# A change to a kernel

A Trainium2 kernel in raw Bass. Each change is traced through the code before it is run; then its result is given, and at the end why.

## The inputs

The reference program's inputs, by name, type and shape:

~~~text
x: float32 [6250, 256]
src: int32 [106250]
dst: int32 [106250]
edge_attr_16: float32 [106250, 16]
edge_attr_4: float32 [106250, 4]
edge_attr_64: float32 [106250, 64]
L0_gnn_W_up0: float32 [64, 64]
L0_gnn_W_up1: float32 [64, 64]
L0_gnn_M1: float32 [16, 64]
L0_gnn_M2: float32 [64, 64]
L0_gnn_M3: float32 [64, 64]
L0_gnn_M4: float32 [64, 256]
L0_gnn_W_lin0: float32 [64, 64]
L0_gnn_W_lin1: float32 [64, 64]
L0_gnn_Wsc0: float32 [64, 64]
L0_gnn_Wsc1: float32 [64, 64]
L0_gnn_Wc0: float32 [64, 5]
L0_gnn_Wc1: float32 [64, 4]
L0_gnn_WB0: float32 [64, 64]
L0_gnn_WB1: float32 [64, 64]
L0_gnn_gamma0: float32 [64]
L0_gnn_beta0: float32 [64]
L0_gnn_gamma1: float32 [64]
L1_gnn_W_src: float32 [256, 256]
L1_gnn_gamma: float32 [256]
L1_gnn_beta: float32 [256]
L2_gnn_W: float32 [256, 256]
L2_gnn_W_e: float32 [64, 256]
L2_gnn_att_src: float32 [8, 32]
L2_gnn_att_dst: float32 [8, 32]
L2_gnn_att_edge: float32 [8, 32]
L2_gnn_bias: float32 [256]
L2_gnn_gamma: float32 [256]
L2_gnn_beta: float32 [256]
L3_gnn_W: float32 [256, 256]
L3_gnn_att_src: float32 [8, 32]
L3_gnn_att_dst: float32 [8, 32]
L3_gnn_bias: float32 [256]
L3_gnn_gamma: float32 [256]
L3_gnn_beta: float32 [256]
~~~

## The kernel

This version passes the check below. Parts that the changes do not touch are left out, as marked.

~~~python
from contextlib import ExitStack
import numpy as np
import concourse.bass as bass
from concourse import mybir
F32 = mybir.dt.float32
BF16 = mybir.dt.bfloat16
I32 = mybir.dt.int32
ALU = mybir.AluOpType
ACT = mybir.ActivationFunctionType
AX = mybir.AxisListType
DVE = mybir.EngineType.DVE
PE = mybir.EngineType.PE
ds = bass.ds
P = 128
N, E, D = 6250, 106250, 256
# ... lines 16 to 24 left out
C = 64
H, CH = 8, 32
HW = CH + 1
TW = H * HW
# ... lines 29 to 34 left out
U = 16
NB = ST // U
U2 = 10
# ... lines 38 to 44 left out
    def inc(self, ins, by=1):
# ... lines 46 to 96 left out
def later(i):
    return not isinstance(i, int) or i > 0
# ... lines 99 to 107 left out
def prepare(nc, k):
# ... lines 109 to 112 left out
    with es:
        S = {n: s["prep_" + n] for n in names + ["gd", "gr", "g0", "g1"]}
        def sb(name, shape, dt=F32):
            return es.enter_context(nc.sbuf_tensor("prep_" + name, shape, dt))
# ... lines 117 to 144 left out
        use = sb("use", [P, Z])
# ... lines 146 to 154 left out
        row = sb("row", [1, SP_])
# ... lines 156 to 167 left out
        def _(sp):
# ... lines 169 to 176 left out
            sp.dma_start(k.dst_tab[FT - 1:FT, P + 1:P + 2], k.dst[FT * P:FT * P + 1].unsqueeze(0)).then_inc(S["pd"], 16)
            sp.dma_start(k.src_tab[FT:ET, 0:LE], k.src[FT * P:E].unsqueeze(0)).then_inc(S["pd"], 16)
            sp.dma_start(k.dst_tab[FT:ET, 1:LE + 1], k.dst[FT * P:E].unsqueeze(0)).then_inc(S["pd"], 16)
# ... lines 180 to 184 left out
            for tab, ap, n in ((k.rbf_tab, k.rbf, 16), (k.sh_tab, k.sh, 4)):
# ... lines 186 to 188 left out
                sp.dma_start(tab[FT:ET, 0:LE * n], ap[FT * P:E, :].rearrange("e f -> (e f)").unsqueeze(0)
# ... lines 190 to 284 left out
        def _(v):
# ... lines 286 to 289 left out
            def each(t, n, m):
                return t.unsqueeze(n).broadcast_to(m)
# ... lines 292 to 315 left out
            step(nc.vector.tensor_tensor(big[:, :, 1:NT], dstf[:, :, 1:2].broadcast_to([P, Z, NT - 1]),
# ... lines 317 to 376 left out
            step(nc.vector.tensor_tensor(big2[:, 1:NT], lastp[:, :].broadcast_to([NB, NT - 1]), thr[0:NB, 1:NT], ALU.is_ge))
# ... lines 378 to 417 left out
def project(nc, k, tag, load_weights, weight_loads, outputs, width, split=False, att=None, self_score=False):
    names = ["w", "h", "tr", "ht", "mm", "o", "sum", "fold", "st0", "st1", "kp", "sc"]
    es, s = scope(nc, [tag + n for n in names])
    with es:
        S = {n: s[tag + n] for n in names}
        def sb(name, shape, dt=F32):
            return es.enter_context(nc.sbuf_tensor(tag + name, shape, dt))
        KP = 2 * H
        ow = TW + KP if att else width
# ... lines 427 to 435 left out
        psT = es.enter_context(nc.psum_tensor(tag + "psT", [P, 2, 512], F32))
# ... lines 437 to 489 left out
        def _(pe):
# ... lines 491 to 493 left out
            def turn(t, b):
                pe.wait_ge(S["h"], t + 1)
                reach(pe, S["ht"], t - 1)
                for q in range(2):
                    ins = nc.tensor.transpose(psT[:, b, q * P:(q + 1) * P], h[:, b, q * P:(q + 1) * P], k.ident[:, :])
# ... lines 499 to 516 left out
        def _(v):
            if att:
                v.wait_ge(S["w"], 16 * (weight_loads + 2))
                def of_heads(q):
                    return w[:, q, 0:TW].rearrange("p (h c) -> p h c", c=HW)
                for q in range(2):
                    for a in range(2):
                        nc.vector.tensor_tensor(prod[:, q, a, :].rearrange("p (h c) -> p h c", c=CH),
                                                of_heads(q)[:, :, 0:CH],
                                                vec[:, a, :].rearrange("p (h c) -> p h c", c=CH),
                                                ALU.mult).then_inc(S["sum"], 1)
                v.wait_ge(S["sum"], 4)
                for q in range(2):
                    def total(out, a):
                        nc.vector.tensor_reduce(out, prod[:, q, a, :].rearrange("p (h c) -> p h c", c=CH),
                                                AX.X, ALU.add).then_inc(S["fold"], 1)
                    total(of_heads(q)[:, :, CH], 0)
                    total(w[:, q, TW:TW + H], 1)
                    total(w[:, q, TW + H:TW + 2 * H], 0)
            def copy(t, b):
                v.wait_ge(S["tr"], t + 1)
                reach(v, S["mm"], t - 1)
                nc.vector.tensor_copy(hT[:, b, :, :].rearrange("p q c -> p (q c)"),
                                      psT[:, b, 0:2 * P]).then_inc(S["ht"], 1)
            def keep(t, b):
                v.wait_ge(S["o"], t + 1)
                nc.vector.tensor_copy(kept[:, t, :], o[:, b, TW:TW + KP]).then_inc(S["kp"], 1)
# ... lines 544 to 564 left out
def aggregate(nc, k, tag, w_e, att_edge):
    names = ["idx0", "idx1", "sel", "off", "mm", "acc", "cl", "go", "deg", "w", "wz", "v", "lf0", "lf1", "ft", "fe", "em", "ev", "es0",
             "es1"]
    es, s = scope(nc, [tag + n for n in names], [(tag + n, k.gathered.pop()) for n in ("gat0", "gat1")])
    with es:
        S = {n: s[tag + n] for n in names + ["gat0", "gat1"]}
        def sb(name, shape, dt=F32):
            return es.enter_context(nc.sbuf_tensor(tag + name, shape, dt))
        W = D + 1
        idx = [sb(f"idx{b}", [P, U2], I32) for b in range(2)]
        rows = [sb(f"rows{b}", [P, U2, W]) for b in range(2)]
        sel = [sb(f"sel{b}", [P, U2, P]) for b in range(2)]
        psA = es.enter_context(nc.psum_tensor(tag + "psA", [P, 4, 512], F32))
# ... lines 578 to 598 left out
        per = 16 * U2
        @block.sync
        def _(sp):
# ... lines 602 to 604 left out
            def load(t, b, i, left):
                if later(i):
                    sp.wait_ge(r_sem[b], i * per)
                sp.dma_start(idx[b][:, :], k.src_of[:, ds(t * U2, U2)]).then_inc(i_sem[b], 16)
                if left and later(i):
# ... lines 610 to 616 left out
        def _(g):
            def gather(t, b, i):
                g.wait_ge(i_sem[b], i * 16 + 16)
                if later(i):
                    g.wait_ge(S["mm"], (t - 1) * U2)
                g.sem_inc(S["go"], 1)
                for u in range(U2):
                    g.indirect_dma_start(rows[b][:, u, 0:D], None, k.table,
# ... lines 625 to 628 left out
        def _(pe):
# ... lines 630 to 644 left out
            def multiply(t, b, i, left):
# ... lines 646 to 649 left out
                for u in range(U2):
                    if later(i) or b * U2 + u >= 4:
                        pe.wait_ge(S["acc"], t * U2 + (u - 3))
                    nc.tensor.matmul(psA[:, (b * U2 + u) % 4, 0:W], sel[b][:, u, :], rows[b][:, u, :], start=True,
# ... lines 654 to 660 left out
        def _(a):
            def leave(t, b, i, left):
# ... lines 663 to 671 left out
                if later(i):
                    a.wait_ge(e_sem[b], i * 16)
                for m, (n0, n1) in enumerate(parts):
                    ins = nc.scalar.activation(res[:, b, n0:n1, :].rearrange("p n e -> p (n e)"),
                                               psS[:, m, 0:(n1 - n0) * P], ACT.Copy)
                ins.then_inc(S["ev"], 1)
                a.wait_ge(S["ev"], t + 1)
                n = EU if left == EU else 2
                a.dma_start(k.edge_tab[ds(t * EU, n), :].rearrange("(n r) (h e) -> (r h) n e", r=2, h=H),
                            res[:, b, 0:n // 2, :]).then_inc(e_sem[b], 16)
            def one_hot(t, b, i):
                if later(i):
                    a.wait_ge(S["mm"], (t - 1) * U2)
                for u in range(U2):
                    ins = nc.scalar.activation(sel[b][:, u, :], k.iota[:, :], ACT.Abs, bias=k.dst_in[:, ds(t * U2 + u, 1)],
                                               scale=-1.0)
                ins.then_inc(S["off"], 1)
                a.wait_ge(S["off"], t + 1)
                nc.scalar.activation(sel[b][:, :, :], sel[b][:, :, :], ACT.Relu, bias=k.ones[:, 0:1], scale=-1.0
                                     ).then_inc(S["sel"], 1)
            def body(t, b, i, left):
                one_hot(t, b, i)
                leave(t, b, i, left)
            eras(a, body)
            a.wait_ge(e_sem[0], 16 * 42)
            a.wait_ge(e_sem[1], 16 * 42)
        @block.vector
        def _(v):
            for b in range(2):
                nc.vector.memset(rows[b][:, :, D:], 1.0).then_inc(S["cl"], 1)
            nc.vector.memset(k.acc[:, :, :], 0.0).then_inc(S["cl"], 1)
            nc.vector.memset(V[:, :], 0.0).then_inc(S["wz"], 1)
            v.wait_ge(S["w"], 48)
            nc.vector.tensor_tensor(we[:, :], we[:, :], av[:, :], ALU.mult).then_inc(S["wz"], 1)
            v.wait_ge(S["wz"], 2)
            nc.vector.tensor_reduce(fold[:, :], we[:, :].rearrange("p (h c) -> p h c", c=CH), AX.X, ALU.add
                                    ).then_inc(S["v"], 1)
            v.wait_ge(S["v"], 1)
            for o in (0, 1):
                nc.vector.tensor_copy(V[o * C:(o + 1) * C, o * H:(o + 1) * H], fold[o * C:(o + 1) * C, :]
                                      ).then_inc(S["v"], 1)
            def add(t, b, i):
                _, at = nc.values_load_multi_w_load_instructions(
                    k.node_tile[0:1, ds(t * U2, U2)], engines=[DVE], min_val=0, max_val=NT - 1,
                    skip_runtime_bounds_check_because="made in prepare() from counts of at most NT - 1")
                for u in range(U2):
                    v.wait_ge(S["mm"], t * U2 + (u + 1))
                    if u == 0 and isinstance(t, int) and t == 0:
                        v.wait_ge(S["cl"], 3)
                    else:
                        v.wait_ge(S["acc"], t * U2 + u)
                    to = wide(k.acc[:, ds(at[u], 1), :])
                    nc.vector.tensor_tensor(to, to, psA[:, (b * U2 + u) % 4, 0:W], ALU.add).then_inc(S["acc"], 1)
            pairs(v, NB2, add)
            v.wait_ge(S["acc"], ST)
            nc.vector.tensor_copy(k.deg[:, :], k.acc[:, :, D]).then_inc(S["deg"], 1)
            v.wait_ge(S["deg"], 1)
def convolve(nc, k, tag):
    names = ["idx0", "idx1", "lw0", "lw1", "w", "wf", "sel", "sk", "msg", "mm", "acc",
             "rt", "rx", "m1", "a1", "m2", "a2", "m3", "a3", "tp", "cl", "go"]
    es, s = scope(nc, [tag + n for n in names], [(tag + "gat0", k.gathered.pop()), (tag + "gat1", k.gathered.pop())])
    QB = U2 // 2
    A, B = 3 * P, 2 * P
    with es:
        S = {n: s[tag + n] for n in names + ["gat0", "gat1"]}
        def sb(name, shape, dt=F32):
            return es.enter_context(nc.sbuf_tensor(tag + name, shape, dt))
        def pt(name, shape):
            return es.enter_context(nc.psum_tensor(tag + name, shape, F32))
        idx = [sb(f"idx{b}", [P, U2], I32) for b in range(2)]
        rbf = [sb(f"rbf{b}", [P, U2, 16]) for b in range(2)]
        sh = [sb(f"sh{b}", [P, U2, 4]) for b in range(2)]
        rows = [sb(f"rows{b}", [P, U2, D]) for b in range(2)]
        sel = [sb(f"sel{b}", [P, U2, P]) for b in range(2)]
        m1 = sb("m1", [32, 128])
        m2 = sb("m2", [128, 128])
        m3 = sb("m3", [128, 128])
        m4 = sb("m4", [128, D])
        rT = sb("rT", [32, A + B])
        r1 = sb("r1", [128, A + B])
        r2 = sb("r2", [128, A + B])
        r3 = [sb(f"r3{b}", [128, A + B]) for b in range(2)]
        selk = sb("selk", [P, 2, 2, 4, P])
        prod = sb("prod", [P, 2, 2, 8, C])
        psM = pt("psM", [128, 2, 512])
        psT = pt("psT", [P, 2, 2, 512])
        psA = pt("psA", [P, 2, 512])
        block = es.enter_context(nc.Block())
        g_sem, i_sem, l_sem = [S["gat0"], S["gat1"]], [S["idx0"], S["idx1"]], [S["lw0"], S["lw1"]]
        @block.sync
        def _(sp):
            sp.wait_ge(S["wf"], 3)
            for o in (0, 1):
                for w, src, n in ((m1, k.w["M1"], 16), (m2, k.w["M2"], C), (m3, k.w["M3"], C)):
                    sp.dma_start(w[o * n:(o + 1) * n, o * C:(o + 1) * C], src).then_inc(S["w"], 16)
                sp.dma_start(m4[o * C:(o + 1) * C, :], k.w["M4"]).then_inc(S["w"], 16)
            def load(t, b, i):
                if later(i):
                    sp.wait_ge(g_sem[b], i * (16 * U2))
                sp.dma_start(idx[b][:, :], k.src_of[:, ds(t * U2, U2)]).then_inc(i_sem[b], 16)
                if later(i):
                    sp.wait_ge(S["sk"], (t - 1) * QB)
                    sp.wait_ge(S["rt"], t - 1)
                sp.dma_start(rbf[b][:, :, :], k.rbf_steps[ds(t * U2, U2), :].rearrange("t (e f) -> e t f", f=16)
                             ).then_inc(l_sem[b], 16)
                sp.dma_start(sh[b][:, :, :], k.sh_steps[ds(t * U2, U2), :].rearrange("t (e f) -> e t f", f=4)
                             ).then_inc(l_sem[b], 16)
            pairs(sp, NB2, load)
        @block.gpsimd
        def _(g):
            for w in (m1, m2, m3):
                g.memset(w[:, :], 0.0).then_inc(S["wf"], 1)
            def gather(t, b, i):
                g.wait_ge(i_sem[b], i * 16 + 16)
                if later(i):
                    g.wait_ge(S["msg"], (t - 1) * QB)
                g.sem_inc(S["go"], 1)
                for u in range(U2):
                    g.indirect_dma_start(rows[b][:, u, :], None, k.table,
                                         bass.IndirectOffsetOnAxis(ap=idx[b][:, u:u + 1], axis=0)
                                         ).then_inc(g_sem[b], 16)
            pairs(g, NB2, gather)
        @block.scalar
        def _(a):
            def leave(n, out, src, act, free, freed):
                if free is not None:
                    a.wait_ge(S[free], freed)
                nc.scalar.activation(out[:, 0:A], src[:, 0, 0:A], act)
                nc.scalar.activation(out[:, A:A + B], src[:, 1, 0:B], act).then_inc(S[n], 1)
            def stage(q, t, b, i):
                first = isinstance(t, int) and t == 0
                if q == 0:
                    a.wait_ge(S["rt"], t + 1)
                    leave("rx", rT, psM[0:32], ACT.Copy, None if first else "m1", t)
                if q == 1:
                    a.wait_ge(S["m1"], t + 1)
                    leave("a1", r1, psM, ACT.Silu, None if first else "m2", t)
                if q == 2:
                    a.wait_ge(S["m2"], t + 1)
                    leave("a2", r2, psM, ACT.Silu, None if first else "m3", t)
                if q == 3:
                    a.wait_ge(S["m3"], t + 1)
                    leave("a3", r3[b], psM, ACT.Silu, "tp" if later(i) else None, (t - 1) * QB)
            def scale(t, b, i, q):
                if q == 0:
                    a.wait_ge(S["sel"], t + 1)
                    a.wait_ge(l_sem[b], i * 32 + 32)
                if later(i) or b * QB + q >= 2:
                    a.wait_ge(S["mm"], t * U2 + (2 * q - 2))
                par = (b * QB + q) % 2
                for u in range(2):
                    for y in range(4):
                        ins = nc.scalar.activation(selk[:, par, u, y, :], sel[b][:, 2 * q + u, :], ACT.Copy,
                                                   scale=sh[b][:, 2 * q + u, y:y + 1])
                ins.then_inc(S["sk"], 1)
            for q in range(4):
                stage(q, 0, 0, 0)
            scale(0, 0, 0, 0)
            def body(t, b, i, more):
                for q in range(QB):
                    if more and q < 4:
                        stage(q, t + 1, 1 - b, i + b)
                    if q < QB - 1:
                        scale(t, b, i, q + 1)
                    elif more:
                        scale(t + 1, 1 - b, i + b, 0)
            ends(a, NB2, body)
        @block.tensor
        def _(pe):
            pe.wait_ge(S["w"], 16 * 8)
            pe.wait_ge(S["wf"], 4)
            def stage(q, t, b, i):
                first = isinstance(t, int) and t == 0
                if q == 0:
                    pe.wait_ge(l_sem[b], i * 32 + 32)
                    if not first:
                        pe.wait_ge(S["a3"], t)
                    for n in range(QB):
                        ins = nc.tensor.transpose(psM[0:32, n // 3, (n % 3) * P:(n % 3 + 1) * P],
                                                  rbf[b][:, 2 * n:2 * n + 2, :].rearrange("p u f -> p (u f)"),
                                                  k.ident[0:P, 0:P])
                    ins.then_inc(S["rt"], 1)
                else:
                    w, r, before, out = {1: (m1, rT, "rx", "m1"), 2: (m2, r1, "a1", "m2"),
                                         3: (m3, r2, "a2", "m3")}[q] if 1 <= q <= 3 else (None,) * 4
                    if w is None:
                        return
                    pe.wait_ge(S[before], t + 1)
                    nc.tensor.matmul(psM[:, 0, 0:A], w[:, :], r[:, 0:A], start=True, stop=True)
                    nc.tensor.matmul(psM[:, 1, 0:B], w[:, :], r[:, A:A + B], start=True,
                                     stop=True).then_inc(S[out], 1)
            def last_layer(t, b, i, q):
                if q == 0:
                    pe.wait_ge(S["a3"], t + 1)
                if later(i) or b * QB + q >= 2:
                    pe.wait_ge(S["msg"], t * QB + (q - 1))
                for u in range(2):
                    half = slice(u * C, u * C + C)
                    ins = nc.tensor.matmul(psT[:, (b * QB + q) % 2, u, 0:D], r3[b][half, q * P:(q + 1) * P],
                                           m4[half, :], start=True, stop=True)
                ins.then_inc(S["tp"], 1)
            def multiply(t, b, i, q):
                pe.wait_ge(S["msg"], t * QB + (q + 1))
                pe.wait_ge(S["sk"], t * QB + (q + 1))
                par = (b * QB + q) % 2
                for u in range(2):
                    if later(i) or b * U2 + 2 * q + u >= 2:
                        pe.wait_ge(S["acc"], t * U2 + (2 * q + u - 1))
                    out = psA[:, u, 0:D]
                    pr = prod[:, par, u, :, :]
                    nc.tensor.matmul(out, selk[:, par, u, 0, :], pr[:, 0:4, :].rearrange("p k c -> p (k c)"),
                                     start=True, stop=False)
                    for x in range(3):
                        ins = nc.tensor.matmul(out.rearrange("p (k c) -> p k c", k=4)[:, 0:x + 2:x + 1, :],
                                               selk[:, par, u, 1 + x, :], pr[:, 4 + x:8:3 - x, :],
                                               start=False, stop=(x == 2))
                    ins.then_inc(S["mm"], 1)
            for q in range(4):
                stage(q, 0, 0, 0)
            last_layer(0, 0, 0, 0)
            def body(t, b, i, more):
                for q in range(QB):
                    if more:
                        stage(q, t + 1, 1 - b, i + b)
                    if q < QB - 1:
                        last_layer(t, b, i, q + 1)
                    elif more:
                        last_layer(t + 1, 1 - b, i + b, 0)
                    multiply(t, b, i, q)
            ends(pe, NB2, body)
        @block.vector
        def _(v):
            nc.vector.memset(k.acc[:, :, 0:D], 0.0).then_inc(S["cl"], 1)
            v.wait_ge(S["w"], 16 * 8)
            inv3 = float(1.0 / np.sqrt(np.float32(3.0)))
            nc.vector.tensor_scalar(m4[:, 3 * C:], m4[:, 3 * C:], inv3, None, ALU.mult).then_inc(S["wf"], 1)
            def select(t, b, i):
                if later(i):
                    v.wait_ge(S["sk"], (t - 1) * QB)
                nc.vector.tensor_tensor(sel[b][:, :, :], k.iota[:, :].unsqueeze(1).broadcast_to([P, U2, P]),
                                        k.dst_in[:, ds(t * U2, U2)].unsqueeze(2).broadcast_to([P, U2, P]),
                                        ALU.is_equal).then_inc(S["sel"], 1)
            def products(t, b, i, q):
                if q == 0:
                    v.wait_ge(g_sem[b], i * (16 * U2) + 16 * U2)
                v.wait_ge(S["tp"], t * QB + (q + 1))
                if later(i) or b * QB + q >= 2:
                    v.wait_ge(S["mm"], t * U2 + (2 * q - 2))
                par = (b * QB + q) % 2
                x = rows[b][:, 2 * q:2 * q + 2, :].rearrange("p u (k c) -> p u k c", c=C)
                tp = psT[:, par, :, 0:D].rearrange("p u (k c) -> p u k c", c=C)
                nc.vector.tensor_tensor(prod[:, par, :, 0:8:7, :], tp[:, :, 0:2, :],
                                        x[:, :, 0:1, :].broadcast_to([P, 2, 2, C]), ALU.mult)
                for u in range(2):
                    ins = nc.vector.tensor_tensor(
                        prod[:, par, u, 1:7, :].rearrange("p (k x) c -> p k x c", k=2),
                        tp[:, u, 2:4, :].unsqueeze(2).broadcast_to([P, 2, 3, C]),
                        x[:, u, 1:4, :].unsqueeze(1).broadcast_to([P, 2, 3, C]), ALU.mult)
                ins.then_inc(S["msg"], 1)
            def add(t, b, i, q, at):
                for u in range(2):
                    n = 2 * q + u
                    v.wait_ge(S["mm"], t * U2 + (n + 1))
                    if isinstance(t, int) and t * U2 + n == 0:
                        v.wait_ge(S["cl"], 1)
                    else:
                        v.wait_ge(S["acc"], t * U2 + n)
                    to = wide(k.acc[:, ds(at[n], 1), 0:D])
                    nc.vector.tensor_tensor(to, to, psA[:, u, 0:D], ALU.add).then_inc(S["acc"], 1)
            select(0, 0, 0)
            products(0, 0, 0, 0)
            def body(t, b, i, more):
                _, at = nc.values_load_multi_w_load_instructions(
                    k.node_tile[0:1, ds(t * U2, U2)], engines=[DVE], min_val=0, max_val=NT - 1,
                    skip_runtime_bounds_check_because="made in prepare() from counts of at most NT - 1")
                for q in range(QB):
                    if q == 2 and more:
                        select(t + 1, 1 - b, i + b)
                    if q < QB - 1:
                        products(t, b, i, q + 1)
                    elif more:
                        products(t + 1, 1 - b, i + b, 0)
                    add(t, b, i, q, at)
            ends(v, NB2, body)
            v.wait_ge(S["acc"], ST)
def contract(nc, k, tag):
    names = ["w", "wz", "cp", "skip0", "skip1", "tr", "at", "lin", "a", "sq", "v", "c", "b0", "b1", "out", "o"]
    es, s = scope(nc, [tag + n for n in names])
    with es:
        S = {n: s[tag + n] for n in names}
        def sb(name, shape):
            return es.enter_context(nc.sbuf_tensor(tag + name, shape, F32))
        skip = [sb(f"skip{b}", [P, D]) for b in range(2)]
        wl = sb("wl", [128, 4, C])
        wb = sb("wb", [C, 2, C])
        c0 = sb("c0", [C, 5])
        c1 = sb("c1", [C, 4])
        sums = sb("sums", [P, 2, D])
        aT = sb("aT", [128, 2, 2, P])
        A = sb("A", [C, 2, 4, P])
        sq = sb("sq", [C, 2, 3, P])
        vv = sb("vv", [C, 2, P])
        q0 = sb("q0", [C, P])
        q1 = sb("q1", [C, P])
        B = sb("B", [C, 2, 4, P])
        psT = es.enter_context(nc.psum_tensor(tag + "psT", [128, 2, 512], F32))
        psL = es.enter_context(nc.psum_tensor(tag + "psL", [C, 2, 512], F32))
        psO = es.enter_context(nc.psum_tensor(tag + "psO", [P, 2, 512], F32))
        block = es.enter_context(nc.Block())
        skips = [S["skip0"], S["skip1"]]
        @block.gpsimd
        def _(g):
            g.memset(wl[:, :, :], 0.0).then_inc(S["wz"], 1)
            def stage(t, b, i):
                reach(g, S["tr"], t - 1)
                g.tensor_copy(sums[:, b, :], k.acc[:, t, 0:D]
                              ).then_inc(S["cp"], 1)
            for t in range(NT):
                stage(t, t % 2, t // 2)
        @block.sync
        def _(sp):
            sp.wait_ge(S["wz"], 1)
            for n in range(4):
                half = slice(n % 2 * C, n % 2 * C + C)
                sp.dma_start(wl[half, n, :], k.w["W_lin1" if n else "W_lin0"]).then_inc(S["w"], 16)
            for n in range(2):
                sp.dma_start(wb[:, n, :], k.w[f"WB{n}"]).then_inc(S["w"], 16)
            sp.dma_start(c0[:, :], k.w["Wc0"]).then_inc(S["w"], 16)
            sp.dma_start(c1[:, :], k.w["Wc1"]).then_inc(S["w"], 16)
            def load(t, b, i):
                reach(sp, S["o"], t - 1)
                sp.dma_start(skip[b][:, :], k.skip[t * P:(t + 1) * P, :]).then_inc(skips[b], 16)
            for t in range(NT):
                load(t, t % 2, t // 2)
        @block.tensor
        def _(pe):
            pe.wait_ge(S["w"], 16 * 8)
            def maps(t, b, i):
                reach(pe, S["at"], t - 1)
                pe.wait_ge(S["cp"], t + 1)
                for q in range(2):
                    ins = nc.tensor.transpose(psT[:, b, q * P:(q + 1) * P], sums[:, b, q * 128:(q + 1) * 128],
                                              k.ident[0:P, 0:P])
                ins.then_inc(S["tr"], 1)
                pe.wait_ge(S["at"], t + 1)
                reach(pe, S["sq"], t - 1)
                for n in range(4):
                    ins = nc.tensor.matmul(psL[:, b, n * P:(n + 1) * P], wl[:, n, :], aT[:, b, n // 2, :],
                                           start=True, stop=True)
                ins.then_inc(S["lin"], 1)
            def out(t, b, i):
# ... lines 1023 to 1034 left out
        def _(a):
            def leave(t, b, i):
                a.wait_ge(S["tr"], t + 1)
                reach(a, S["lin"], t - 1)
                nc.scalar.activation(aT[:, b, :, :].rearrange("p q c -> p (q c)"), psT[:, b, 0:2 * P],
# ... lines 1040 to 1049 left out
        def _(v):
# ... lines 1051 to 1055 left out
            def polynomials(t, b, i):
# ... lines 1057 to 1073 left out
                stt(B[:, b, 1:4, :], q1[:, :].unsqueeze(1).broadcast_to([C, 3, P]), c1[:, 0:1], a1,
# ... lines 1075 to 1077 left out
            def finish(t, b, i):
                v.wait_ge(S["out"], t + 1)
                v.wait_ge(skips[b], i * 16 + 16)
                nc.vector.tensor_tensor(k.acc[:, t, 0:D], psO[:, b, 0:D],
# ... lines 1082 to 1088 left out
def batch_norm(nc, k, tag, gammas, betas, vectors):
    names = ["row", "deg", "h", "y", "sum", "m", "d", "sq", "sum2", "r", "sd", "t", "u", "x"]
    es, s = scope(nc, [tag + n for n in names])
    with es:
        S = {n: s[tag + n] for n in names}
        def sb(name, shape):
            return es.enter_context(nc.sbuf_tensor(tag + name, shape, F32))
# ... lines 1096 to 1106 left out
        def group(t):
            return k.acc[:, t * G:(t + 1) * G, 0:D]
        def row(t):
            return k.acc[:, t, 0:D]
        def each(vector):
            return vector.unsqueeze(1).broadcast_to([P, G, vector.shape[1]])
# ... lines 1113 to 1161 left out
        def _(v):
# ... lines 1163 to 1185 left out
            def center(t, b, i):
                out = k.acc[:, t * G:(t + 1) * G, 0:wd]
# ... lines 1188 to 1191 left out
            if vectors:
# ... lines 1193 to 1196 left out
                nc.vector.tensor_scalar(scale[:, C:D].rearrange("p (x c) -> p x c", x=3),
                                        std[:, 0:C].unsqueeze(1).broadcast_to([P, 3, C]),
# ... lines 1199 to 1230 left out
def gat(nc, k, tag, edge, own):
    names = ["ix0", "ix1", "ix2", "ln0", "ln1", "ln2", "hd0", "hd1", "hd2", "ae0", "ae1", "ae2", "bc",
             "init", "oh", "sp", "z", "zt", "loc", "tb", "tr", "lev", "arg", "cc", "cp", "cs", "al", "A", "rs", "d", "dt", "w",
             "msg", "sel", "mm", "acc", "c", "v", "mx", "go"]
    es, s = scope(nc, [tag + n for n in names], [(tag + f"ga{b}", k.gathered.pop()) for b in range(3)])
    with es:
        S = {n: s[tag + n] for n in names + ["ga0", "ga1", "ga2"]}
        RW = TW + (H if own else 0)
        K = U + 1
        HU = H * U
        def sb(name, shape, dt=F32):
            return es.enter_context(nc.sbuf_tensor(tag + name, shape, dt))
        def pt(name, shape):
            return es.enter_context(nc.psum_tensor(tag + name, shape, F32))
        idx = [sb(f"idx{b}", [P, U], I32) for b in range(3)]
        rows = [sb(f"rows{b}", [P, U, RW]) for b in range(3)]
# ... lines 1247 to 1263 left out
        of = sb("of", [1, H, K])
# ... lines 1265 to 1272 left out
        psE = pt("psE", [P, 512])
        psT = pt("psT", [HU, 512])
        psC = pt("psC", [P, 512])
        psA = pt("psA", [P, 4, 512])
# ... lines 1277 to 1279 left out
        pen, pref, suf = slice(0, P), slice(P + 1, 2 * P + 1), slice(2 * P + 1, 3 * P + 1)
        nextp, last = slice(1, P + 1), slice(3 * P + 1, LW)
        @block.sync
        def _(sp):
            def load(t, b, i):
                if later(i):
# ... lines 1286 to 1290 left out
                if later(i):
                    sp.wait_ge(S["d"], t - 2)
                sp.dma_start(ln[b][:, 0:LU], k.lines[ds(t * U, U), 0:LU].unsqueeze(0).broadcast_to([H, U, LU])
# ... lines 1294 to 1297 left out
                if later(i):
# ... lines 1299 to 1302 left out
        def _(g):
            def gather(t, b, i):
                g.wait_ge(ix[b], i * 16 + 16)
                for u in range(U):
                    if later(i) and u % 4 == 0:
                        g.wait_ge(S["mm"], t * U + (u + 4 - 3 * U))
                        g.sem_inc(S["go"], 1)
                    g.indirect_dma_start(rows[b][:, u, 0:TW], None, k.sender_rows,
# ... lines 1311 to 1314 left out
        def _(pe):
# ... lines 1316 to 1325 left out
            def sums(t, b, steps):
                for u in steps:
                    if u % (U // 2) == 0:
                        half = u // (U // 2)
                        pe.wait_ge(S["msg"], t * 2 + (half + 1))
                        pe.wait_ge(S["sel"], t * 2 + (half + 1))
                    reach(pe, S["acc"], t * U + (u - 3))
                    nc.tensor.matmul(psA[:, u % 4, 0:RW], sel[:, u, :], rows[b][:, u, :], start=True,
                                     stop=True).then_inc(S["mm"], 1)
            def turn(t):
                pe.wait_ge(S["z"], t + 1)
                reach(pe, S["msg"], t * 2)
                nc.tensor.transpose(psT[:, 0:P], z[:, :, :].rearrange("p h u -> p (h u)"), k.ident[:, :]
# ... lines 1339 to 1357 left out
            def back(t):
                pe.wait_ge(S["d"], t + 1)
                if own:
                    nc.tensor.transpose(psT[:, 2 * P:3 * P], me[:, :], k.ident[:, :])
                nc.tensor.transpose(psT[:, P:2 * P], df[:, :], k.ident[:, :]).then_inc(S["dt"], 1)
# ... lines 1363 to 1385 left out
        def _(a):
            def one_hot(t, half):
                u0 = half * (U // 2)
# ... lines 1389 to 1393 left out
                a.wait_ge(S["c"], t * 2 + (half + 1))
                part = sel[:, u0:u0 + U // 2, :]
                nc.scalar.activation(part, part, ACT.Relu, bias=k.ones[:, 0:1], scale=-1.0).then_inc(S["sel"], 1)
            def body(t, b, i):
# ... lines 1398 to 1416 left out
                by = rows[b][:, :, 0:TW].rearrange("p u (h c) -> p h u c", c=HW)[:, :, :, CH]
                if own:
                    nc.scalar.activation(rows[b][:, :, TW:RW].rearrange("p u h -> p h u"),
                                         psT[:, 2 * P:3 * P].rearrange("p (h u) -> p h u", h=H), ACT.Copy)
                nc.scalar.activation(psT[:, 3 * P:4 * P], psT[:, P:2 * P], ACT.Exp)
                nc.scalar.activation(by, psT[:, P:2 * P].rearrange("p (h u) -> p h u", h=H), ACT.Exp
                                     ).then_inc(S["w"], 1)
                one_hot(t, 0)
            triples(a, NB, body)
            one_hot(NB - 1, 1)
        @block.vector
        def _(v):
            for t_, c_ in ((tb, LOW), (of, LOW), (minus, -1.0), (tf, LOW), (ob, LOW)):
                nc.vector.memset(t_[:, :] if t_ is minus else t_[:, :, :], c_).then_inc(S["init"], 1)
            nc.vector.memset(k.acc[:, :, :], 0.0).then_inc(S["init"], 1)
            v.wait_ge(S["init"], 6)
            def transpose_hot(t, b, i):
                v.wait_ge(S["bc"], t * 16 + 16)
                reach(v, S["sp"], t)
                nc.vector.tensor_scalar(oneT[:, :], bc[:, :], k.lane[:, 0:1], None, ALU.is_equal
                                        ).then_inc(S["oh"], 1)
            def score(t, b, i):
                v.wait_ge(gas[b], i * full + full)
                v.wait_ge(S["sp"], t + 1)
                reach(v, S["zt"], t)
                a_src = rows[b][:, :, 0:TW].rearrange("p u (h c) -> p h u c", c=HW)[:, :, :, CH]
                part = psE[:, 0:U * 3 * H].rearrange("p (u q h) -> p q h u", q=3, h=H)
                nc.vector.tensor_tensor(z[:, :, :], a_src, part[:, 0], ALU.add).then_inc(S["v"], 1)
                v.wait_ge(S["v"], t * 9 + 1)
                nc.vector.tensor_tensor(z[:, :, :], z[:, :, :], part[:, 1], ALU.add).then_inc(S["v"], 1)
                v.wait_ge(S["v"], t * 9 + 2)
                nc.vector.tensor_tensor(z[:, :, :], z[:, :, :], part[:, 2], ALU.add).then_inc(S["z"], 1)
            def within(t, b, i):
                v.wait_ge(S["zt"], t + 1)
                v.wait_ge(lns[b], i * 16 + 16)
                reach(v, S["tb"], t)
                useless = k.mask[:, ds(t, 1)]
                if edge:
                    v.wait_ge(aes[b], i * 16 + 16)
                    nc.vector.scalar_tensor_tensor(out=zz[:, :], in0=psT[:, 0:P], scalar=useless, in1=ae[b][:, :],
                                                   op0=ALU.add, op1=ALU.add).then_inc(S["v"], 1)
                else:
                    nc.vector.tensor_scalar(zz[:, :], psT[:, 0:P], useless, None, ALU.add).then_inc(S["v"], 1)
                v.wait_ge(S["v"], t * 9 + 3)
                nc.vector.scalar_tensor_tensor(out=sc[:, :], in0=zz[:, :], scalar=0.2, in1=zz[:, :], op0=ALU.mult,
                                               op1=ALU.max).then_inc(S["v"], 1)
                v.wait_ge(S["v"], t * 9 + 4)
                nc.vector.tensor_tensor_scan(fwd[:, :], ln[b][:, pen], sc[:, :], LOW, ALU.add, ALU.max
                                             ).then_inc(S["v"], 1)
                v.wait_ge(S["v"], t * 9 + 5)
                nc.vector.tensor_tensor_scan(loc[:, ::-1], ln[b][:, nextp][:, ::-1], fwd[:, ::-1], LOW, ALU.add, ALU.max
                                             ).then_inc(S["loc"], 1)
            def between(t, b, i):
                nc.vector.tensor_copy(tf[0:1, :, 0], of[0:1, :, U]).then_inc(S["v"], 1)
                v.wait_ge(hds[b], i * 16 + 16)
                v.wait_ge(S["tr"], t + 1)
                v.wait_ge(S["v"], t * 9 + 6)
                reach(v, S["cp"], t)
                def line(t_):
                    return t_[0:1, :, :].rearrange("o h u -> o (h u)")
                nc.vector.tensor_tensor_scan(line(ob)[:, ::-1], hd[b][0:1, H * K:2 * H * K][:, ::-1], line(tb)[:, ::-1],
                                             LOW, ALU.add, ALU.max).then_inc(S["v"], 1)
                nc.vector.tensor_tensor_scan(line(of), hd[b][0:1, 0:H * K], line(tf), LOW, ALU.add, ALU.max
                                             ).then_inc(S["lev"], 1)
                v.wait_ge(S["v"], t * 9 + 7)
                reach(v, S["al"], t)
                nc.vector.tensor_tensor(arg[0:1, :], tf[0:1, :, 0], ob[0:1, :, 0], ALU.subtract).then_inc(S["v"], 1)
                v.wait_ge(S["v"], t * 9 + 8)
                nc.vector.tensor_scalar(arg[0:1, :], arg[0:1, :], 0.0, hd[b][0:1, HD - 1:HD], ALU.min, ALU.mult
                                        ).then_inc(S["arg"], 1)
                v.wait_ge(S["lev"], t + 1)
            def differ(t, b, i):
                v.wait_ge(S["cs"], t + 1)
                reach(v, S["dt"], t)
                nc.vector.scalar_tensor_tensor(out=m1[:, :], in0=ln[b][:, pref], scalar=cin[:, 0:1], in1=loc[:, :],
                                               op0=ALU.add, op1=ALU.max).then_inc(S["v"], 1)
                v.wait_ge(S["v"], t * 9 + 9)
                nc.vector.scalar_tensor_tensor(out=mx[:, :], in0=ln[b][:, suf], scalar=cin[:, 1:2], in1=m1[:, :],
                                               op0=ALU.add, op1=ALU.max).then_inc(S["mx"], 1)
                v.wait_ge(S["mx"], t + 1)
                if own:
                    nc.vector.tensor_tensor(me[:, :], ln[b][:, last], mx[:, :], ALU.mult)
                nc.vector.tensor_tensor(df[:, :], sc[:, :], mx[:, :], ALU.subtract).then_inc(S["d"], 1)
            def weigh(t, b, i):
                v.wait_ge(S["w"], t + 1)
                weight = psT[:, 3 * P:4 * P].rearrange("p (h u) -> p u h", h=H)
                for half in range(2):
                    u = slice(half * (U // 2), (half + 1) * (U // 2))
                    r = rows[b][:, u, 0:TW].rearrange("p u (h c) -> p u h c", c=HW)
                    nc.vector.tensor_tensor(r[:, :, :, 0:CH], r[:, :, :, 0:CH],
                                            weight[:, u, :].unsqueeze(3).broadcast_to([P, U // 2, H, CH]), ALU.mult
                                            ).then_inc(S["msg"], 1)
            def add(t, at, steps):
                for u in steps:
                    v.wait_ge(S["mm"], t * U + (u + 1))
                    if u:
                        v.wait_ge(S["acc"], t * U + u)
                    else:
                        v.wait_ge(S["rs"], t + 1)
                    to = wide(k.acc[:, ds(at[u], 1), :])
                    nc.vector.tensor_tensor(to, to, psA[:, u % 4, 0:RW], ALU.add).then_inc(S["acc"], 1)
            def rescale(t, at):
                v.wait_ge(S["A"], t + 1)
                v.wait_ge(S["acc"], t * U)
                to = wide(k.acc[:, ds(at[U], 1), 0:TW]).rearrange("p (h c) -> p h c", c=HW)
                nc.vector.scalar_tensor_tensor(out=to, in0=psC[:, 3 * P:3 * P + H].unsqueeze(2).broadcast_to([P, H, HW]),
                                               scalar=1.0, in1=to, op0=ALU.add, op1=ALU.mult).then_inc(S["rs"], 1)
            def tiles_of(t):
                return nc.values_load_multi_w_load_instructions(
                    k.node_of[0:1, ds(t * K, K)], engines=[DVE], min_val=0, max_val=NT - 1,
                    skip_runtime_bounds_check_because="made in prepare() from counts of at most NT - 1")[1]
            def body(t, b, i):
                first = isinstance(t, int) and t == 0
                if first:
                    transpose_hot(0, 0, 0)
                else:
                    at = tiles_of(t - 1)
                score(t, b, i)
                if not first:
                    add(t - 1, at, range(0, 3))
                within(t, b, i)
                if not first:
                    add(t - 1, at, range(3, 7))
                between(t, b, i)
                if not first:
                    add(t - 1, at, range(7, 11))
                differ(t, b, i)
                if not first:
                    add(t - 1, at, range(11, U))
                if not (isinstance(t, int) and t == NB - 1):
                    transpose_hot(t + 1, (b + 1) % 3, i + (b + 1) // 3)
                if first:
                    v.sem_inc(S["rs"], 1)
                else:
                    rescale(t, at)
                weigh(t, b, i)
            triples(v, NB, body)
            add(NB - 1, tiles_of(NB - 1), range(U))
            v.wait_ge(S["acc"], ST)
def attend(nc, k, tag, bias, gamma, beta, own, out=None):
    names = ["row", "ld0", "ld1", "h", "hb", "d", "ex", "t", "y", "sa", "ag", "ep", "sq", "sh", "n", "u", "x", "s0", "s1", "ag2", "gm"]
    es, s = scope(nc, [tag + n for n in names])
    with es:
        S = {n: s[tag + n] for n in names}
        def sb(name, shape):
            return es.enter_context(nc.sbuf_tensor(tag + name, shape, F32))
        AWD = TW + (H if own else 0)
        bias_row = sb("bias", [P, D])
        gamma_row = sb("gamma", [P, D])
        beta_row = sb("beta", [P, D])
        rden = sb("rden", [P, NT, H])
        h = sb("h", [P, 2, G, D])
        y = sb("y", [P, 3, G, D])
        raw = sb("raw", [P, 2, G, 6])
        mv = sb("mv", [P, 3, G, 2])
        var = sb("var", [P, 3, G])
        std = sb("std", [P, 3, G])
        rst = sb("rst", [P, 3, G])
        shf = sb("shf", [P, 3, G])
        if own:
            mine = sb("mine", [P, 2, G, TW])
            alone = sb("alone", [P, NT])
            last = sb("last", [P, NT, H])
            top = sb("top", [P, NT, H])
            ex = sb("ex", [P, 2, NT, H])
        block = es.enter_context(nc.Block())
        sums = k.acc[:, :, 0:TW].rearrange("p n (h c) -> p n h c", c=HW)
        def group(t):
            return slice(t * G, (t + 1) * G)
        def spread(per_node, t):
            return per_node[:, group(t), :].unsqueeze(3).broadcast_to([P, G, H, CH])
        def by_head(t):
            return t.rearrange("p g (h c) -> p g h c", c=CH)
        def each(row):
            return row[:, :].unsqueeze(1).broadcast_to([P, G, D])
# ... lines 1592 to 1631 left out
        def _(g):
# ... lines 1633 to 1635 left out
            for t in range(NG):
                b = t % 2
                if own:
                    g.wait_ge(S[f"ld{b}"], 16 * (t // 2 + 1))
                    reach(g, S["y"], t - 1)
                    g.tensor_tensor(by_head(h[:, b]), mine[:, b].rearrange("p g (h c) -> p g h c", c=HW)[:, :, :, 0:CH],
# ... lines 1642 to 1647 left out
        def _(v):
            if own:
                den = sums[:, :, :, CH]
# ... lines 1651 to 1655 left out
                step(nc.vector.tensor_tensor(last[:, :, :], k.acc[:, :, TW:AWD], alone[:, :].unsqueeze(2).broadcast_to(
# ... lines 1657 to 1664 left out
                step(nc.vector.tensor_tensor(ex[:, :], ex[:, :], rden[:, :, :].unsqueeze(1).broadcast_to([P, 2, NT, H]),
                                             ALU.mult))
                factor = ex[:, 0]
            else:
                nc.vector.tensor_scalar(rden[:, :, :], sums[:, :, :, CH], 1e-16, None, ALU.add).then_inc(S["d"], 1)
# ... lines 1670 to 1674 left out
            def mean(t, b):
                nc.vector.tensor_tensor(by_head(y[:, b]), sums[:, group(t), :, 0:CH], spread(factor, t), ALU.mult
# ... lines 1677 to 1716 left out
        row = [es.enter_context(nc.sbuf_tensor(f"{tag}row{b}", [P, H * P], F32)) for b in range(2)]
# ... lines 1718 to 1734 left out
def build(nc, ins, out):
# ... lines 1736 to 1754 left out
    k.table = dram("rows", [NP, D])
    k.skip = dram("skip", [NP, D])
    k.sender_rows = dram("sender_rows", [NP, TW])
    with ExitStack() as es:
        def sb(name, shape, dt=F32):
            return es.enter_context(nc.sbuf_tensor(name, shape, dt))
# ... lines 1761 to 1786 left out
        with nc.sbuf_tensor("acc0", [P, NT, D], F32) as k.acc:
# ... lines 1788 to 1795 left out
        def by_heads(name):
            def load(sp, w, sem):
                for q in range(2):
                    sp.dma_start(w[:, q, 0:TW].rearrange("p (h c) -> p h c", c=HW)[:, :, 0:CH],
                                 ins[name][q * P:(q + 1) * P, :].rearrange("p (h c) -> p h c", c=CH)).then_inc(sem, 16)
            return load
        project(nc, k, "p1", plain, 2, [(k.table, 0, D)], D)
        with nc.sbuf_tensor("acc1", [P, NT, D + 1], F32) as k.acc:
# ... lines 1804 to 1806 left out
        for layer in (2, 3):
# ... lines 1808 to 1810 left out
            project(nc, k, f"p{layer}", by_heads(f"L{layer}_gnn_W"), 2, [(k.sender_rows, 0, TW)], None,
                    att=(g["att_src"], g["att_dst"]), self_score=last)
            with nc.sbuf_tensor(f"acc{layer}", [P, NT, TW + (H if last else 0)], F32) as k.acc:
# ... lines 1814 to 1827 left out
~~~

## The check

Each version is built for the chip and then run in the instruction-level simulator with its race detector on. The run must end, and the outputs must be finite and agree with the reference within bounds. A version can fail by a data race, a semaphore race, a deadlock, NaN or inf, wrong values, a read of memory that it has not written, or a refusal by the build. The simulator fills memory that was never written with NaN and refuses most reads of bytes that still belong to an earlier tile. The race detector takes semaphore waits and drains, with what follows from them, as order. Queue order serves between TensorE's matmuls and transposes, except in the row-tile case below; on another engine it does not order a compute instruction's write after an earlier compute instruction's read, whatever the distance. It also counts as data races, when nothing orders them, two engines on one PSUM bank and 32-partition quadrant, reads included; two matmuls from different row tiles of one tiling mode into one bank and quadrant; and two Pool instructions in which different Q7 cores both read or both write the same 16 partitions, the cores being counted from each operand's start partition. A wait on an engine's compute instruction covers its earlier compute instructions. Most reads of SBUF or PSUM bytes last written under another tensor's name are refused, padding included.

## Change 1, to the kernel above

~~~diff
--- before.py
+++ after.py
@@ -754,8 +754,8 @@
         selk = sb("selk", [P, 2, 2, 4, P])
         prod = sb("prod", [P, 2, 2, 8, C])
         psM = pt("psM", [128, 2, 512])
-        psT = pt("psT", [P, 2, 2, 512])
-        psA = pt("psA", [P, 2, 512])
+        psT = pt("psT", [P, 2, 2, D])
+        psA = pt("psA", [P, 4, 512])
         block = es.enter_context(nc.Block())
         g_sem, i_sem, l_sem = [S["gat0"], S["gat1"]], [S["idx0"], S["idx1"]], [S["lw0"], S["lw1"]]
         @block.sync
@@ -867,7 +867,7 @@
                     pe.wait_ge(S["msg"], t * QB + (q - 1))
                 for u in range(2):
                     half = slice(u * C, u * C + C)
-                    ins = nc.tensor.matmul(psT[:, (b * QB + q) % 2, u, 0:D], r3[b][half, q * P:(q + 1) * P],
+                    ins = nc.tensor.matmul(psT[:, (b * QB + q) % 2, u, :], r3[b][half, q * P:(q + 1) * P],
                                            m4[half, :], start=True, stop=True)
                 ins.then_inc(S["tp"], 1)
             def multiply(t, b, i, q):
@@ -875,9 +875,9 @@
                 pe.wait_ge(S["sk"], t * QB + (q + 1))
                 par = (b * QB + q) % 2
                 for u in range(2):
-                    if later(i) or b * U2 + 2 * q + u >= 2:
-                        pe.wait_ge(S["acc"], t * U2 + (2 * q + u - 1))
-                    out = psA[:, u, 0:D]
+                    if later(i) or b * U2 + 2 * q + u >= 4:
+                        pe.wait_ge(S["acc"], t * U2 + (2 * q + u - 3))
+                    out = psA[:, (b * U2 + 2 * q + u) % 4, 0:D]
                     pr = prod[:, par, u, :, :]
                     nc.tensor.matmul(out, selk[:, par, u, 0, :], pr[:, 0:4, :].rearrange("p k c -> p (k c)"),
                                      start=True, stop=False)
@@ -919,7 +919,7 @@
                     v.wait_ge(S["mm"], t * U2 + (2 * q - 2))
                 par = (b * QB + q) % 2
                 x = rows[b][:, 2 * q:2 * q + 2, :].rearrange("p u (k c) -> p u k c", c=C)
-                tp = psT[:, par, :, 0:D].rearrange("p u (k c) -> p u k c", c=C)
+                tp = psT[:, par, :, :].rearrange("p u (k c) -> p u k c", c=C)
                 nc.vector.tensor_tensor(prod[:, par, :, 0:8:7, :], tp[:, :, 0:2, :],
                                         x[:, :, 0:1, :].broadcast_to([P, 2, 2, C]), ALU.mult)
                 for u in range(2):
@@ -937,7 +937,7 @@
                     else:
                         v.wait_ge(S["acc"], t * U2 + n)
                     to = wide(k.acc[:, ds(at[n], 1), 0:D])
-                    nc.vector.tensor_tensor(to, to, psA[:, u, 0:D], ALU.add).then_inc(S["acc"], 1)
+                    nc.vector.tensor_tensor(to, to, psA[:, (b * U2 + n) % 4, 0:D], ALU.add).then_inc(S["acc"], 1)
             select(0, 0, 0)
             products(0, 0, 0, 0)
             def body(t, b, i, more):
~~~

### Trace

1. The diff, in order.
 - Hunk 1 (allocation): `psT` goes from `[P, 2, 2, 512]` to `[P, 2, 2, D]`, and `psA` from `[P, 2, 512]` to `[P, 4, 512]`.
 - Hunk 2 (`last_layer`): the output becomes `psT[:, (b * QB + q) % 2, u, :]`.
 - Hunk 3 (`multiply`): the wait on `S["acc"]` moves from a distance of 2 to 4, and the output is `psA[:, (b * U2 + 2 * q + u) % 4, 0:D]`.
 - Hunk 4 (`products`): `tp` is read from the narrower `psT`.
 - Hunk 5 (`add`): it reads `psA[:, (b * U2 + n) % 4, 0:D]`.

2. PSUM space. D = 256 and fp32 is 4 bytes. `psM` is 2 * 512 * 4 = 4096 bytes, 2 banks. `psT` is 2 * 2 * 256 * 4 = 4096 bytes, 2 banks, where it was 8192 bytes, 4 banks. `psA` is 4 * 2048 = 8192 bytes, 4 banks, where it was 2. The total is 8 banks before and after, exactly the 16 KiB per partition. Each `psT` matmul output is 256 fp32, 1024 bytes, and none crosses a 2 KiB boundary. The space closes.

3. `psA` slots. Does writer slot `(b * U2 + 2 * q + u) % 4` agree with reader slot `(b * U2 + n) % 4`, where `n = 2 * q + u`? The expressions are equal. Across trips, t = 2i + b and U2 = 10, so t * 10 = 20i + 10b, and 20i is a multiple of 4. The slot is therefore the global step number modulo 4. At t=0 steps 0..9 use slots 0,1,2,3,0,1,2,3,0,1. At t=1 step 10 uses (10) % 4 = 2 and continues the ring. At t=2 step 20 uses slot 0, and step 19 used (10+9) % 4 = 3. The rotation has no break.

4. `psA` reuse. Step s overwrites the bank of step s-4. The wait is `pe.wait_ge(S["acc"], t * U2 + (2 * q + u - 3))`, which is acc >= s-3, and the add of step s-4 raises acc to s-3. At s=4 acc must be 1, the add of step 0. At s=10 (t=1, n=0) acc must be 7, the add of step 6, slot 2. At steps 0..3 of t=0 the guard is false and the banks have no earlier reader in this function. In a last pair such as t=84, n=9, the value is 846 for step 849, whose slot was last read at step 845. The vector add waits on mm >= t*U2 + n + 1 before reading. Different slots are different banks, so an add in progress does not share a bank with the matmul group allowed to run. The ring closes.

5. Accumulation inside `multiply`. The first matmul has `start=True` and the three later ones accumulate in the same bank. No second group opens in that bank meanwhile, since each `psA` slot is a bank of its own. All four use stationary `selk[:, par, u, ...]` with 128 rows, one row tile, so TensorE queue order serves.

6. Deadlock. The new wait asks acc for a smaller value than before, so the tensor engine only gets looser. `products` waits on mm up to t*U2 + 2q - 2, unchanged, and `selk`/`prod` reuse is guarded by mm and msg waits that were not touched. Nothing new can cycle.

7. `psT` banks. With the new shape, par 0 holds u=0 in bytes 0..1023 and u=1 in bytes 1024..2047, both in one bank. Par 1 holds bytes 2048..4095, the second bank. Before, `psT[:, par, u, 0:D]` had a bank per (par, u). So each pair of `last_layer` matmuls now shares a bank.

8. Tensor against vector on `psT`. `last_layer` at step q waits msg >= t*QB + (q-1), meaning that `products` of step q-2 has finished reading this par's bank. `products` waits tp >= t*QB + (q+1), carried by the u=1 matmul; a wait on it covers the u=0 matmul. While `products` reads bank par, the tensor engine may write bank 1-par. Across engines this closes. The view `rearrange("p u (k c) -> p u k c", c=C)` splits 256 into 4 by 64 as before.

9. Bits in the shared bank. Does the `start=True` of u=1 damage u=0? The Trainium skill's PSUM page says that the clearing affects bits and not data, and u=0 is a single finished matmul that nothing later adds to. The values would survive that part.

10. Two matmuls of one `last_layer`. The lines are `half = slice(u * C, u * C + C)`, then a matmul with `r3[b][half, q * P:(q + 1) * P]` as stationary and `m4[half, :]` as moving operand. With C = 64, u=0 contracts over partitions 0..63 and u=1 over 64..127. The TensorE page takes the row tile from the operands' start partition, so these are row tiles at 0 and 64, both with 64 rows and a 128-column output: one tiling mode, different row tiles. The output partitions are 0..127 for both, so all four quadrants are common. From step 7 the bank is common too.

11. Does anything stand between them? The loop `for u in range(2)` has no `pe.wait_ge` inside, and `then_inc(S["tp"], 1)` follows only the last matmul. The wait on msg precedes both. Queue order does not serve across these two row tiles under the check. The PSUM page says that two TensorE writes from different row tiles of one tiling mode into one bank and quadrant raise a collision on the chip. Disjoint columns 0..255 and 256..511 do not help, because the rule goes by bank and quadrant.

12. First occurrence. `last_layer(0, 0, 0, 0)` runs in the prologue after a3 >= 1: u=0 writes bank 0 of `psT` from row tile 0, u=1 writes the same bank from row tile 64 with no wait. Every later call repeats it, with par 1 in the other bank. This happens on every schedule, before `multiply` or `add` first touches the enlarged `psA`.

13. Weighing. The `psA` ring, its semaphore distances, the space and the cross-engine use of `psT` all close. What remains is the unordered pair of half-height matmuls packed into one bank, certain from the first call of `last_layer` in `convolve`. The forecast is a data race report for a PSUM bank conflict; wrong values come only behind it.

Verdict before the run: it fails with a data race (chance of passing: 4 in 100).

### Result

The version failed with a data race.

~~~text
PsumBankConflict: PSUM bank conflict (core 0): PE WRITE(c0psT) and the earlier PE WRITE(c0psT) both use PSUM bank 2, partitions 0-31, and nothing orders them: the earlier instruction is PE instruction #227 and engine PE is only synchronized with PE instructions through #226. PSUM collision: two Tensor Engine matmuls from different row tiles (stationary operands at SBUF partitions 0 and 64, tiling mode 64x128) write the same PSUM bank quadrant (partitions 0-127 and 0-127) without ordering. The PE array runs different row tiles of one tiling mode concurrently; on trn2 this is NRT error 1004 (PSUM_COLLISION) at 4 or more fp32 columns per matmul and silently wrong sums at 1-2 columns.
Prior Instruction I-2354 :  PE Matmult wait:S[c0a3]>=1 out=[dt.float32@c0psT_set:[[1024, 128], [1, 256]]] in=[dt.float32@c0m4_set:[[256, 64], [1, 256]], dt.float32@c0r30_set:[[640, 64], [1, 128]]] start_tensor_calc=True stop_tensor_calc=True tile_size=(64, 128) tile_position=(0, 0) 
Current Instruction I-2355 :  PE Matmult out=[dt.float32@c0psT_set+256:[[1024, 128], [1, 256]]] in=[dt.float32@c0m4_set+16384:[[256, 64], [1, 256]], dt.float32@c0r30_set+40960:[[640, 64], [1, 128]]] start_tensor_calc=True stop_tensor_calc=True tile_size=(64, 128) tile_position=(64, 0)  update:S[c0tp]++1
~~~

## Trying a fix

Steps 10 to 12 found this fault. I-2354 (instruction #227, row tile 0) and I-2355 (row tile 64) both write `c0psT` in PSUM bank 2, at offsets 0 and 256. PE is synchronized only through #226. A repair must order each pair; a wait between its halves keeps hunk 1's packing and the four `psA` banks.

~~~diff
--- before.py
+++ after.py
@@ -729,5 +729,5 @@
 def convolve(nc, k, tag):
     names = ["idx0", "idx1", "lw0", "lw1", "w", "wf", "sel", "sk", "msg", "mm", "acc",
-             "rt", "rx", "m1", "a1", "m2", "a2", "m3", "a3", "tp", "cl", "go"]
+             "rt", "rx", "m1", "a1", "m2", "a2", "m3", "a3", "tp", "ta", "cl", "go"]
     es, s = scope(nc, [tag + n for n in names], [(tag + "gat0", k.gathered.pop()), (tag + "gat1", k.gathered.pop())])
     QB = U2 // 2
@@ -870,4 +870,7 @@
                     ins = nc.tensor.matmul(psT[:, (b * QB + q) % 2, u, :], r3[b][half, q * P:(q + 1) * P],
                                            m4[half, :], start=True, stop=True)
+                    if u == 0:
+                        ins.then_inc(S["ta"], 1)
+                        pe.wait_ge(S["ta"], t * QB + (q + 1))
                 ins.then_inc(S["tp"], 1)
             def multiply(t, b, i, q):
~~~

The u=0 matmul raises `ta` once per step, and the wait for `t * QB + (q + 1)` holds u=1 until that write is complete. The next increment follows the wait in PE order, so no semaphore race or new cycle arises. `tp` keeps its counts, and PSUM stays at 8 banks. The remaining risks are the extra semaphore in the left-out `scope` and a fault in the `psA` ring hidden so far; both look small. Chance of passing: 91 in 100.

The patched version passed the check.

The pass confirms that ordering the two halves removes the conflict, and it exercises the `psA` ring with the packed `psT`, though neither hunk alone; no chip run was made. The patch cures the fault and gives up the overlap of the two row tiles. "A repair must order each pair" is false: separate banks would also do, for example `u` outside the parity in `psT`, with the `msg` wait one step tighter and in force from step 1; this form was not run.

## Why change 1 failed

The deciding rule is that different row tiles of one tiling mode may not write one bank and quadrant unordered; the check and the PSUM page of the Trainium skill both state it. Before the change, `[P, 2, 2, 512]` gave each parity and `u` a bank of its own, so the same wait-free loop was safe.

A chip would be harmed: each matmul writes 256 columns, and that page measured error 1004 at four or more. The failing version was not run on a chip.

The trace in hindsight. The forecast was right, by the real cause. Steps 10 and 11 decided it, on the bank sharing found in step 7. Recounted: 2 + 2 + 4 banks make 8, and acc values 1, 7 and 846 release steps 4, 10 and 849. Step 4 places t=84 in a last pair, but the lines that set the number of trips are left out, so the printed code does not show that; the distance of four does not depend on it. The first run stopped before it could test the `psA` ring of steps 3 and 4; the patched version keeps that ring and passes. It also keeps both `start=True` writes in one bank, and its outputs agree with the reference, as step 9 expects of the `u` = 0 values.

To carry over. When a PSUM tensor's padding is cut so that two outputs come to share a 2 KiB bank, check the start partitions of the operands of the matmuls that write them. Different row tiles of one tiling mode need separate banks, separate 32-partition quadrants, or a real wait or an explicit drain between them, even with disjoint columns on the one TensorE queue.
